# A change to a kernel

A Trainium2 kernel in Tile. Each change is traced through the code before it is run; then its result is given, and at the end why.

## The inputs

From the reference program:

~~~python
kernel_name = 'mk_conv_attn_hybrid_d4_conv_nchw128_9806b4'
~~~

The reference program's inputs, by name, type and shape:

~~~text
x: float32 [4, 128, 64, 64]
L0_conv_w_value: float32 [128, 128]
L0_conv_b_value: float32 [128]
L0_conv_w_off: float32 [128, 256]
L0_conv_b_off: float32 [256]
L0_conv_w_out: float32 [128, 128]
L0_conv_b_out: float32 [128]
L0_conv_bn_gamma: float32 [128]
L0_conv_bn_beta: float32 [128]
L0_conv_bn_mean: float32 [128]
L0_conv_bn_var: float32 [128]
L1_conv_lin1_w: float32 [128, 128]
L1_conv_lin1_b: float32 [128]
L1_conv_dw_w: float32 [128, 1, 3, 3]
L1_conv_dw_b: float32 [128]
L1_conv_fc_in_w: float32 [128, 32]
L1_conv_mam_in_w: float32 [2, 32, 257]
L1_conv_mam_conv_w: float32 [2, 192, 4]
L1_conv_mam_conv_b: float32 [2, 192]
L1_conv_mam_dt_bias: float32 [2, 1]
L1_conv_mam_A_log: float32 [2, 1]
L1_conv_mam_D: float32 [2, 1]
L1_conv_mam_norm_w: float32 [2, 64]
L1_conv_mam_out_w: float32 [2, 64, 32]
L1_conv_fc_out_w: float32 [32, 128]
L1_conv_bn_g: float32 [128]
L1_conv_bn_b: float32 [128]
L1_conv_conv4_w: float32 [128, 128]
L1_conv_conv4_b: float32 [128]
L2_attn_theta_attn: float32 [8]
L2_attn_phi_ffn: float32 [8]
L2_attn_w1: float32 [2048, 8]
L2_attn_b1: float32 [2048]
L2_attn_w2: float32 [128, 2048]
L2_attn_b2: float32 [128]
L2_attn_gamma1: float32 [128]
L2_attn_beta1: float32 [128]
L2_attn_gamma2: float32 [128]
L2_attn_beta2: float32 [128]
L2_ffn_router_w: float32 [128, 8]
L2_ffn_router_b: float32 [8]
L2_ffn_expert_w: float32 [8, 128, 128]
L2_ffn_expert_b: float32 [8, 128]
L3_attn_W1: float32 [256, 16]
L3_attn_b1: float32 [16]
L3_attn_w2: float32 [16, 1]
L3_attn_b2: float32 [1]
L3_ffn_router_w: float32 [128, 8]
L3_ffn_router_b: float32 [8]
L3_ffn_expert_w: float32 [8, 128, 128]
L3_ffn_expert_b: float32 [8, 128]
~~~

## The kernel

This version passes the check below. Parts that the changes do not touch are left out, as marked.

~~~python
from contextlib import ExitStack
import concourse.bass as bass
import concourse.tile as tile
from concourse import mybir
from concourse.masks import make_identity
from concourse._compat import with_exitstack
F32 = mybir.dt.float32
I32 = mybir.dt.int32
F32R = mybir.dt.float32r
AF = mybir.ActivationFunctionType
ALU = mybir.AluOpType
AX = mybir.AxisListType
PSUM = bass.MemoryType.PSUM
DRAM = bass.MemoryType.DRAM
P = 128
NB = 4
# ... lines 17 to 22 left out
G, KP, CG = 8, 9, 16
GK = G * KP
NE = 8
# ... lines 26 to 46 left out
    at, out = 0, {}
# ... lines 48 to 65 left out
class Kernel:
# ... lines 67 to 91 left out
    def layer0(self):
# ... lines 93 to 97 left out
        TG = 4
        NQS = NR // TG
        NO = 27
        M = TG * G
        TW = HW + 2 * E
        NWO = P + NO * G
        with ExitStack() as outer:
            fp = outer.enter_context(tc.tile_pool(name="d0x", bufs=1))
            over = fp.tile([1, 1], I32, name="over")
            with ExitStack() as ctx:
# ... lines 108 to 111 left out
                qp = ctx.enter_context(tc.tile_pool(name="d0q", bufs=2))
# ... lines 113 to 151 left out
                above = cp.tile([P, P], F32, name="above")
# ... lines 153 to 180 left out
                slot = cp.tile([P, NB * NR], F32, name="slot")
# ... lines 182 to 197 left out
                oms = [dram.tile([P, NO * M], F32, name=f"oms{i}") for i in range(NB * NQS)]
# ... lines 199 to 233 left out
                    bn = cp.tile([P, NWO], F32R, name="bn", bufs=2)
                    nc.vector.scalar_tensor_tensor(bn, bs[:, 0], self.ident[:, 1:2], bs[:, 1], ALU.mult, ALU.add)
                    wn = cp.tile([P, NWO], F32, name="wn", bufs=2)
                    nc.vector.tensor_scalar(wn, w, rstd, None, ALU.mult)
                    maps[n] = (wn, bn)
                for _ in statistics(0, nc):
                    pass
                nc = InOrder(tc)
                def stream(n, q):
                    xs = X[:, n * L:(n + 1) * L].rearrange("p (h t x) -> p t h x", h=2, t=NR)
                    return xs[:, TG * q:TG * (q + 1)]
                def tile_order(z):
                    return z.rearrange("p (t h x) -> p t h x", t=TG, h=2)
                def columns(n, q):
                    return slice(n * NR + TG * q, n * NR + TG * (q + 1))
                def tents(om, m, r):
                    D = 2 * r + 1
                    o = om[:, 0:18 * m]
                    tent = wp.tile([P, D, 18 * m], F32, name=f"tent{r}", tag="tent")
                    ab = wp.tile([P, 18 * m], F32, name=f"ab{r}", tag="t0")
                    for d in range(-r, r + 1):
                        if abs(d) == r:
                            k = R2 + r - 1
                            nc.scalar.activation(tent[:, d + r, :], o, AF.Relu, bias=shift[:, k:k + 1],
                                                 scale=float(d // r))
                        else:
                            nc.scalar.activation(ab, o, AF.Abs, bias=shift[:, d + R2:d + R2 + 1])
                            nc.scalar.activation(tent[:, d + r, :], ab, AF.Relu, bias=self.ones[:, 0:1],
                                                 scale=-1.0)
                    return tent
                def near(i):
                    mask = read[i][:, 18 * M:27 * M].rearrange("p (j t g) -> p j t g", j=KP, t=TG)
                    masks = wp.tile([P, KP, TG, G], F32, name="masks")
                    for k in range(TG):
                        nc.scalar.activation(masks[:, :, k, :], mask[:, :, k, :], AF.Copy,
                                             scale=fine[:, i * TG + k:i * TG + k + 1])
                    return masks.rearrange("p j t g -> p (j t g)")
                def weights(mask, tent, wt, m, r):
                    D = 2 * r + 1
                    N = 2 * r + 3
                    ty = tent[:, :, 9 * m:]
                    nc.vector.tensor_tensor(ty, ty, mask.unsqueeze(1).to_broadcast([P, D, 9 * m]), ALU.mult)
                    C = 3 * m
                    Q = wp.tile([P, D, N, C], F32, name=f"Q{r}", tag="Q")
                    def product(out, kx, d0, d1):
                        sh = [P, D, d1 - d0, C]
                        nc.vector.tensor_tensor(
                            out, tent[:, :, 9 * m + kx * C:9 * m + (kx + 1) * C].unsqueeze(2).to_broadcast(sh),
                            tent[:, d0:d1, kx * C:(kx + 1) * C].unsqueeze(1).to_broadcast(sh), ALU.mult)
                    def add(out, a, b):
                        nc.vector.tensor_tensor(out, a, b, ALU.add)
                    product(Q[:, :, 0:D, :], 0, 0, D)
                    product(Q[:, :, D:N, :], 2, D - 2, D)
                    yield
                    t0 = wp.tile([P, D, D, C], F32, name=f"t0{r}", tag="t0")
                    product(t0, 1, 0, D)
                    add(Q[:, :, 1:D + 1, :], Q[:, :, 1:D + 1, :], t0)
                    t1 = wp.tile([P, D, D - 2, C], F32, name=f"t1{r}", tag="t0")
                    product(t1, 2, 0, D - 2)
                    add(Q[:, :, 2:D, :], Q[:, :, 2:D, :], t1)
                    yield
                    wv = wt.rearrange("p s u m -> p u s m")
                    def at(d0, d1, ky):
                        return Q[:, d0:d1, :, ky * m:(ky + 1) * m]
                    nc.scalar.copy(wv[:, 0], at(0, 1, 0)[:, 0])
                    nc.scalar.copy(wv[:, D + 1], at(D - 1, D, 2)[:, 0])
                    add(wv[:, 1:D], at(1, D, 0), at(0, D - 1, 1))
                    add(wv[:, D], at(D - 1, D, 1)[:, 0], at(D - 2, D - 1, 2)[:, 0])
                    add(wv[:, 2:D], wv[:, 2:D], at(0, D - 2, 2))
                    yield
                def which(a):
                    return a // NQS, (a - 1) % NQS
                ordered, mapped, staged, marks, rare = {}, {}, {}, {}, {}
                def order(a):
                    n, q = which(a)
                    xr = qp.tile([P, TG, P], F32, name="xr")
                    nc.scalar.copy(xr.rearrange("p t (h x) -> p t h x", h=2), stream(n, q))
                    ordered[a] = xr
                def project(a, k):
                    n, q = which(a)
# ... lines 314 to 320 stand in the diff
                    nc.tensor.matmul(ps[:, 0:NWO], onesr, bn, start=False, stop=True)
                    mapped[a, k] = ps
                def evict(a, k):
                    n, q = which(a)
                    vb, om = staged[a]
                    ps = mapped.pop((a, k))
                    nc.scalar.copy(om[:, 0:NO, k, :], ps[:, P:NWO].rearrange("p (j g) -> p j g", g=G))
                    nc.scalar.copy(vb[:, k, :], ps[:, 0:P])
                    if k == TG - 1:
                        nc.scalar.copy(om[:, NO], place[:, TG * q:TG * q + TG].unsqueeze(2)
                                       .to_broadcast([P, TG, G]))
                        for h in range(2):
                            y = E + NR * h + TG * q
                            plain.sync.dma_start(tabs[n][E:E + HW, y:y + TG, :], vb[64 * h:64 * h + 64])
                        plain.sync.dma_start(oms[n * NQS + q], om[:, 0:NO].rearrange("p j t g -> p (j t g)"))
                def flags(a):
                    n, q = which(a)
                    om, ts = staged[a][1], columns(n, q)
                    nc.vector.tensor_reduce(wide[:, ts], om[:, 0:18].rearrange("p j t g -> p t j g"),
                                            AX.XY, ALU.max, apply_absolute_value=True)
                    fl = sm.tile([P, TG], F32, name="fl")
                    nc.vector.tensor_scalar(fl, wide[:, ts], float(R), None, ALU.is_gt)
                    nc.scalar.activation(fine[:, ts], fl, AF.Identity, bias=self.ones[:, 0:1], scale=-1.0)
                    k = a % NQS
                    nc.vector.tensor_tensor_scan(cum[:, n, k, 1:TG + 1], self.ones[:, 0:TG], fl,
                                                 cum[:, n, k, 0:1], ALU.mult, ALU.add)
                    nc.vector.tensor_copy(cum[:, n, k + 1, 0:1], cum[:, n, k, TG:TG + 1])
                    marks[a] = fl
                def rank(a):
                    n, q = which(a)
                    fl, k = marks[a], a % NQS
                    ps = pr_.tile([P, 512], F32, name="psr")
                    nc.tensor.matmul(ps[:, 0:1], tri, cum[:, n, k + 1, 0:1], start=True, stop=False)
                    nc.tensor.matmul(ps[:, 0:1], above, cum[:, n, k, 0:1], start=False, stop=True)
                    rk = sm.tile([P, 1], F32, name="rk")
                    nc.scalar.copy(rk, ps[:, 0:1])
                    nc.vector.scalar_tensor_tensor(slot[:, columns(n, q)], cum[:, n, k, 1:TG + 1], rk, fl,
                                                   ALU.add, ALU.mult)
                def onehot(n, q, name, bufs=1):
                    oh = wp.tile([P, TG, P], F32, name=name, bufs=bufs)
                    for k in range(TG):
                        t = n * NR + TG * q + k
                        nc.scalar.activation(oh[:, k, :], count, AF.Abs, bias=slot[:, t:t + 1], scale=-1.0)
                    nc.scalar.activation(oh, oh, AF.Relu, bias=self.ones[:, 0:1], scale=-1.0)
                    return oh
                def collect(a, oh):
                    n, q = which(a)
                    om = staged[a][1]
                    if a % NQS == 0:
                        rare[n] = pc.tile([P, 512], F32, name="rare")
                    for k in range(TG):
                        nc.tensor.matmul(rare[n][:, 0:(NO + 1) * G], oh[:, k, :], om[:, :, k, :],
                                         start=(a % NQS == 0 and k == 0),
                                         stop=(a % NQS == NQS - 1 and k == TG - 1))
                mended = {}
                def exceptions(n):
                    oc = wp.tile([P, NO + 1, G], F32, name="oc")
                    ocf = oc.rearrange("p j g -> p (j g)")
                    nc.scalar.copy(ocf, rare[n][:, 0:(NO + 1) * G])
                    idx = wp.tile([P, W2], I32, name="idx")
                    nc.vector.tensor_scalar(idx, reach, oc[:, NO, 0:1], None, ALU.add)
                    t = tabs[n]
                    runs = bass.AP(t.tensor, t.offset, [[P, TW * TW], [1, P]])
                    wt = wp.tile([P, W2, W2, G], F32, name="wt2")
                    def gather(s):
                        px = qp.tile([P, W2, P], F32, name="px", bufs=2)
                        nc.gpsimd.indirect_dma_start(
                            out=px.rearrange("p u c -> p (u c)"), out_offset=None, in_=runs,
                            in_offset=bass.IndirectOffsetOnAxis(ap=idx[:, s:s + 1], axis=0))
                        return px
                    near_by = [gather(0), gather(1)]
                    yield
                    tent2 = tents(ocf, G, R2)
                    yield
                    yield from weights(ocf[:, 18 * G:27 * G], tent2, wt, G, R2)
                    ps = None
                    for s in range(W2):
                        px = near_by.pop(0)
                        nc.vector.tensor_tensor(
                            px.rearrange("p u (g c) -> p (u g) c", c=CG),
# ... lines 401 to 428 left out
                        plain.sync.dma_start(v[64 * h:64 * h + 64], tabs[n][x:x + HW, y:y + TG + W - 1, :])
                    moved[s] = v
                products, wts, read = {}, {}, {}
                def fetch(i):
                    om = qp.tile([P, NO * M], F32, name="omr")
                    plain.sync.dma_start(om, oms[i])
                    read[i] = om
                def multiply(i, s):
                    pr = qp.tile([P, W, TG * P], F32, name="pr")
                    v = moved[s]
                    v = bass.AP(v.tensor, v.offset, [list(v.ap[0]), [P, W], [CG, M], [1, CG]])
                    nc.vector.tensor_tensor(
                        pr.rearrange("p u (m c) -> p u m c", c=CG), v,
                        wts[i][:, s].unsqueeze(3).to_broadcast([P, W, M, CG]), ALU.mult)
                    products[s] = pr
                    if i + 1 < NB * NQS:
                        move(i + 1, s)
                sums, turned = {}, {}
                def accumulate(i, s):
                    if s == 0:
                        sums[i] = pa.tile([P, TG * P], F32, name="acc")
                    for u in range(W):
                        for k in range(TG):
                            ks = slice(k * P, (k + 1) * P)
                            nc.tensor.matmul(sums[i][:, ks], products[s][:, u, ks], self.ident, is_transpose=True,
                                             start=(s == 0 and u == 0 and k == 0),
                                             stop=(s == W - 1 and u == W - 1), skip_group_check=True)
                def turn(i):
                    aT = qp.tile([P, TG * P], F32, name="aT", bufs=5)
                    nc.scalar.copy(aT, sums[i])
                    turned[i] = aT
                def spread(i, oh):
                    ps = pt.tile([P, TG * P], F32, name="poh", tag="pt")
                    for k in range(TG):
                        nc.tensor.transpose(ps[:, k * P:(k + 1) * P], oh[:, k, :], self.ident)
                    oT = wp.tile([P, TG * P], F32, name="oT", bufs=1)
                    nc.scalar.copy(oT, ps)
                    return oT
                def finish(i, oT):
                    pO = pt.tile([P, TG * P], F32, name="pO", tag="pt")
                    nc.tensor.matmul(pO, w_out, turned[i], start=True, stop=False)
                    nc.tensor.matmul(pO, mended[i // NQS], oT, start=False, stop=True)
                    sl = wp.tile([P, TG * P], F32, name="sl")
                    nc.scalar.activation(sl, pO, AF.Silu, bias=bbi, scale=bsc)
                    return sl
                def settle(i, sl):
                    xs = stream(*divmod(i, NQS))
                    nc.gpsimd.tensor_tensor(xs, xs, tile_order(sl), ALU.add)
                LAST_R = NB * NQS
                ends = {}
                for n in range(NB):
                    for k, qs in ((5, (0, 1)), (6, (2, 3)), (7, (4, 5)), (8, (6, 7))):
                        ends.setdefault(n * NQS + k, []).extend(n * NQS + q for q in qs)
                extra, stat, tent, wgen, mask = None, None, None, None, None
                order(0)
                before = []
                for r in range(-4, LAST_R + 1):
                    if r < 0:
                        ahead = [2 * (r + 4), 2 * (r + 4) + 1]
                    else:
                        ahead = [r + NQS] if r + NQS < NB * NQS else []
                    nxt = ahead[-1] + 1 if ahead else None
                    if r >= 0 and r % NQS == 1 and r < LAST_R:
                        extra = exceptions(r // NQS)
                    if r == -3:
                        stat = statistics(1, nc)
                    if r >= 0 and r % NQS == 3 and r // NQS + 2 < NB:
                        stat = statistics(r // NQS + 2, nc)
                    live = 0 <= r < LAST_R
                    coming = 0 <= r + 1 < LAST_R
                    if coming and r == -1:
                        for s in range(W):
                            move(0, s)
                    if 0 <= r + 2 < LAST_R:
                        fetch(r + 2)
                    if r == -2:
                        tent, mask = tents(read[0], M, R), near(0)
                    if coming:
                        wts[r + 1] = qp.tile([P, W, W, M], F32, name="wt")
                        wgen = weights(mask, tent, wts[r + 1], M, R)
# ... lines 509 to 521 stand in the diff
                            if k + 1 < W:
# ... lines 523 to 537 stand in the diff
                            if k == 0:
                                for a in before:
                                    rank(a)
                                ohs = [onehot(*divmod(i, NQS), "ohs", 2) for i in fins]
                                left = list(zip(fins, ohs))
                                held = None
                            if k == 2:
                                ohc = [onehot(*which(a), "ohc") for a in before]
                            if k == W - 1:
                                for a, oh in zip(before, ohc):
                                    collect(a, oh)
                        if r > 0:
                            if held is not None:
                                settle(held[0], finish(*held))
                                held = None
                            if k > 0 and left:
                                i, oh = left.pop(0)
                                held = i, spread(i, oh)
                        if k == TG - 1 and nxt is not None and nxt < NB * NQS:
                            order(nxt)
                        if k == W - 1:
                            if 0 <= r + 2 < LAST_R and r >= -1:
                                tent, mask = tents(read[r + 2], M, R), near(r + 2)
                            if coming:
                                multiply(r + 1, 0)
                            for a in ahead:
                                flags(a)
                        if extra is not None:
                            next(extra, None)
                    before = ahead
                nc = plain
                m = cp.tile([P, 2], F32, name="m")
                nc.vector.tensor_reduce(m[:, 0:1], wide, AX.X, ALU.max)
                ps = pr_.tile([P, 512], F32, name="psr")
                nc.tensor.matmul(ps[:, 0:NB], self.ones, cum[:, :, NQS, 0], start=True, stop=True)
                nc.vector.tensor_reduce(m[:, 1:2], ps[:, 0:NB], AX.X, ALU.max)
                nc.vector.tensor_scalar(m[:, 0:1], m[:, 0:1], float(R2), None, ALU.is_le)
                nc.vector.tensor_scalar(m[:, 1:2], m[:, 1:2], float(P), None, ALU.is_le)
                nc.vector.tensor_mul(m[:, 0:1], m[:, 0:1], m[:, 1:2])
                pm = pp.tile([P, 512], F32, name="pm", tag="pp")
                nc.tensor.transpose(pm[0:1, 0:P], m[:, 0:1], self.ident)
                mm = cp.tile([1, 1], F32, name="mm")
                nc.vector.tensor_reduce(mm, pm[0:1, 0:P], AX.X, ALU.min)
                nc.vector.tensor_scalar(over, mm, -1.0, 1.0, ALU.mult, ALU.add)
            flag = nc.values_load(over, skip_runtime_bounds_check_because="0 or 1, and only compared")
            with tc.If(flag > 0):
                self.layer0_gather()
    def layer0_gather(self):
        tc, nc, X = self.tc, self.nc, self.X
        for n in range(NB):
            for h in range(2):
                s = slice(n * L + h * L // 2, n * L + (h + 1) * L // 2)
                nc.sync.dma_start(X[:, s], self.ins["x"][n][:, h * L // 2:(h + 1) * L // 2])
        with ExitStack() as ctx:
            cp = ctx.enter_context(tc.tile_pool(name="l0c", bufs=1))
            sm = ctx.enter_context(tc.tile_pool(name="l0s", bufs=2))
            qp = ctx.enter_context(tc.tile_pool(name="l0q", bufs=3))
            gp = ctx.enter_context(tc.tile_pool(name="l0g", bufs=3))
            ip = ctx.enter_context(tc.tile_pool(name="l0i", bufs=1))
            dram = ctx.enter_context(tc.tile_pool(name="l0d", bufs=1, space=DRAM))
            pt = ctx.enter_context(tc.tile_pool(name="l0pt", bufs=3, space=PSUM))
            po = ctx.enter_context(tc.tile_pool(name="l0po", bufs=2, space=PSUM))
            pd = ctx.enter_context(tc.tile_pool(name="l0pd", bufs=1, space=PSUM))
            w_value = self.load(cp, "w_value", [P, P])
            w_off = self.load(cp, "w_off", [P, G * 32])
            w_out = self.load(cp, "w_out", [P, P])
            w_off27 = w_off.rearrange("p (g j) -> p g j", j=32)[:, :, 0:27]
            b_off = self.row("b_off")
            gm = cp.tile([P, P], F32, name="gm")
            gmv = gm.rearrange("p (g c) -> p g c", c=4)
            nc.gpsimd.memset(gm, 0.25)
            nc.gpsimd.affine_select(out=gmv, in_=gmv, compare_op=ALU.is_ge, fill=0.0, base=0,
                                    pattern=[[-4, 32], [0, 4]], channel_multiplier=1)
            nc.gpsimd.affine_select(out=gmv, in_=gmv, compare_op=ALU.is_ge, fill=0.0, base=3,
                                    pattern=[[4, 32], [0, 4]], channel_multiplier=-1)
            bsc = cp.tile([P, 1], F32, name="bsc")
            bbi = cp.tile([P, 1], F32, name="bbi")
            nc.scalar.activation(bsc, self.col("bn0_v"), AF.Sqrt, bias=self.eps5)
            nc.vector.reciprocal(bsc, bsc)
            nc.vector.tensor_mul(bsc, bsc, self.col("bn0_g"))
            nc.vector.tensor_sub(bbi, self.col("b_out"), self.col("bn0_m"))
            nc.vector.tensor_mul(bbi, bbi, bsc)
# ... lines 620 to 630 left out
            by = cp.tile([P, NT, KP], F32, name="by")
# ... lines 632 to 648 left out
            for n in range(NB):
# ... lines 650 to 677 left out
                for b in range(NQ // P):
# ... lines 679 to 684 left out
                    quad = qp.tile([P, G, 4, CG], F32, name="quad")
# ... lines 686 to 692 left out
                for q in range(NT // TQ):
# ... lines 694 to 741 left out
                    for h in range(TQ // 4):
                        pT = pd.tile([P, 512], F32, name="pT", tag="pT")
                        for v in range(4):
# ... lines 745 to 754 left out
                            acc = qp.tile([P, G, CG], F32, name="acc")
# ... lines 756 to 759 left out
                        aT = qp.tile([P, 512], F32, name="aT", bufs=2)
# ... lines 761 to 763 left out
                        sl = qp.tile([P, 512], F32, name="sl", bufs=2)
# ... lines 765 to 768 left out
    def layer1(self, after):
# ... lines 770 to 776 left out
        with ExitStack() as ctx:
# ... lines 778 to 897 left out
            def project(g, j):
                if j == 0:
                    groups[g] = Group()
                    groups[g].tm = gp.tile([P, GS, 384], F32, name="tm", bufs=4)
                    groups[g].u = sp.tile(sh, F32, name="u", bufs=4)
                q = groups[g]
                ps = mm("pstm")
                psv = ps.rearrange("p (d e) -> p d e", d=2)
                for dr in range(2):
                    nc.tensor.matmul(psv[:, dr, 0:193], s4(g, dr, j), wx[:, dr, 64:257], start=True, stop=True)
                q.pt = psv
# ... lines 909 to 1049 left out
            def within(g, j):
                q = groups[g]
                lm = weighted.pop((g, j))
# ... lines 1053 to 1112 left out
            for G in range(-AHEAD, N + 1):
# ... lines 1114 to 1126 left out
                for j in range(GS):
# ... lines 1128 to 1152 left out
                    if first:
                        project(G + 3, j)
# ... lines 1155 to 1243 left out
    def layer2(self):
# ... lines 1245 to 1248 left out
        with ExitStack() as ctx:
# ... lines 1250 to 1326 left out
            def mapped(name, g, dst, t):
                mean, rstd = st.pop((name, g))
# ... lines 1329 to 1349 left out
            def a_less(g):
                k, c = st.pop(("k", g)), st.pop(("c", g))
# ... lines 1352 to 1354 left out
            def a_products(g):
                a, u = st.pop(("a", g)), st["u", g]
# ... lines 1357 to 1360 left out
            def b_norm(g):
                x1 = st["x1", g] = ap.tile([P, GT, P], F32, name="x1", bufs=4)
                mapped("B", g, x1, st.pop(("u", g)))
# ... lines 1364 to 1372 left out
            def b_spread(g):
                q = st.pop(("q", g))
# ... lines 1375 to 1386 left out
            def turned(g, h):
                st["qT", g, h] = sm.tile([P, 512], F32R, name="qT")
                S.copy(st["qT", g, h], st.pop(("pqt", g, h)))
            def fed(g, h):
                st["ff", g, h] = hp.tile([P, 512], F32, name="ff", bufs=2)
                S.activation(st["ff", g, h], st.pop(("pff", g, h)), AF.Identity, bias=self.col("ffn_b2"))
            def turn_back(g, h):
                ff = st.pop(("ff", g, h))
# ... lines 1395 to 1397 left out
            def d_add(g, h):
                x1 = st["x1", g][:, 4 * h:4 * h + 4, :]
                V.tensor_add(x1, x1, st.pop(("ptt", g, h)))
# ... lines 1401 to 1411 left out
            def d_sum(g):
                u, t = st.pop(("u2", g)), stream(g)
                st.pop(("x1", g)), st.pop(("D", g))
# ... lines 1415 to 1436 left out
            def summed(g, h, m):
                if m == 0:
                    st["pff", g, h] = pf.tile([P, 512], F32, name="pff")
                hids = st.pop(("hid", g, h, m))
# ... lines 1441 to 1534 left out
    def moe(self, layer):
# ... lines 1536 to 1539 left out
        with ExitStack() as ctx:
# ... lines 1541 to 1559 left out
            rank = cp.tile([P, NE], F32, name="rank")
            nc.gpsimd.iota(ri, pattern=[[-1, NE]], base=NE, channel_multiplier=0)
            nc.vector.tensor_copy(rank, ri)
# ... lines 1563 to 1588 left out
            def logits(i):
                n, t0 = SIZES[i], first[i]
                nmr, rstd = st.pop(("norm", i))
# ... lines 1592 to 1615 left out
            def gates(i):
                n = SIZES[i]
                vT, lT = st.pop(("logits", i))
# ... lines 1619 to 1643 left out
                for k in range(2):
# ... lines 1645 to 1647 left out
                    nc.vector.tensor_tensor(one, one, rank.unsqueeze(1).to_broadcast(sh), ALU.mult)
# ... lines 1649 to 1795 left out
    def attention(self):
# ... lines 1797 to 1800 left out
        with ExitStack() as outer:
# ... lines 1802 to 1807 left out
            with ExitStack() as ctx:
# ... lines 1809 to 1891 left out
                    t = bp.tile([P, 512], F32, name=f"{to}{k}" + (f"_{q}" if to == "G" else ""),
                                bufs=1 if to == "G" else 3)
# ... lines 1894 to 1899 left out
                    nc.vector.tensor_reduce(top[:, 8 * n + q, (to == "G") * 2 + k:(to == "G") * 2 + k + 1], t,
                                            AX.X, ALU.max)
# ... lines 1902 to 1909 left out
                def products(block, side, again, before, summed):
                    den = num = None
                    now, new = spaces.pop(0), rp.tile([P, 4, 512], F32, name="r", bufs=RB)
# ... lines 1913 to 1918 left out
                    if before is not None:
                        n0, ib0, parts0, end0, cs0, side0, r0 = before
# ... lines 1921 to 2080 left out
                def step(block, parts=()):
# ... lines 2082 to 2085 left out
                    new_held, new_sum, new = products(block, side, again, waiting.pop(), sums.pop())
# ... lines 2087 to 2096 left out
                for n in range(NB):
                    for ib in range(8):
                        todo = list(blocks(ib))
                        for r, parts in enumerate(todo):
                            step((n, ib, parts, r == len(todo) - 1), plan.pop(k, ()))
# ... lines 2102 to 2219 left out
def _lay_out(np, i):
# ... lines 2221 to 2246 left out
    order = np.r_[128:192, 0:128]
    w4 = np.zeros((4, 32, 2, 257), np.float32)
    t4 = np.zeros((4, 32, 2, 192), np.float32)
    for d in range(2):
        for m in range(4):
            w4[m, :, d, 0:192] = w[d][:, 64:256][:, order]
            t4[m, :, d, :] = taps[d][order, 3 - m if d == 0 else m]
# ... lines 2254 to 2286 left out
~~~

## The check

Each version is built for the chip and then run in the instruction-level simulator with its race detector on. The run must end, and the outputs must be finite and agree with the reference within bounds. A version can fail by a data race, a semaphore race, a deadlock, NaN or inf, wrong values, a read of memory that it has not written, or a refusal by the build. The simulator fills memory that was never written with NaN and refuses most reads of bytes that still belong to an earlier tile. Tile gives a tile its slot at its first write; tiles of one tag take their slots in the order in which the code first writes them, while other ready work may be reordered; a deadlock over slots is found when the kernel is built. The race detector takes semaphore waits and drains, with what follows from them, as order. Queue order serves between TensorE's matmuls and transposes, except in the row-tile case below; on another engine it does not order a compute instruction's write after an earlier compute instruction's read, whatever the distance. It also counts as data races, when nothing orders them, two engines on one PSUM bank and 32-partition quadrant, reads included; two matmuls from different row tiles of one tiling mode into one bank and quadrant; and two Pool instructions in which different Q7 cores both read or both write the same 16 partitions, the cores being counted from each operand's start partition. A wait on an engine's compute instruction covers its earlier compute instructions. Most reads of SBUF or PSUM bytes last written under another tensor's name are refused, padding included.

## Change 1, to the kernel above

~~~diff
--- before.py
+++ after.py
@@ -314,7 +314,7 @@
                     wn, bn = maps[n]
                     if k == 0:
                         staged[a] = (qp.tile([P, TG, P], F32, name="vb"),
-                                     qp.tile([P, NO + 1, TG, G], F32, name="omw"))
+                                     qp.tile([P, NO + 1, TG, G], F32, name="omw", bufs=3))
                     vb, om = staged[a]
                     ps = pp.tile([P, 512], F32, name="psp", tag="pp")
                     nc.tensor.matmul(ps[:, 0:NWO], ordered[a][:, k, :], wn, start=True, stop=False)
@@ -509,13 +509,6 @@
                     fins = ends.get(r, [])
                     if 1 <= r <= LAST_R:
                         turn(r - 1)
-                    def gathering():
-                        for a in before:
-                            rank(a)
-                        for a in before:
-                            collect(a, onehot(*which(a), "ohc"))
-                    if r <= 0:
-                        gathering()
                     for k in range(W):
                         if live:
                             accumulate(r, k)
@@ -523,15 +516,28 @@
                                 multiply(r, k + 1)
                         if coming and k < 3:
                             next(wgen)
-                        for a in ahead:
-                            if k and r >= 0:
+                        if r <= 0 and before:
+                            for a in before if k == 0 else ():
+                                rank(a)
+                            if k in (1, 3):
+                                early = onehot(*which(before[k // 2]), "ohc")
+                            if k in (2, 4):
+                                collect(before[k // 2 - 1], early)
+                        if r < 0 and k < TG:
+                            a = ahead[k // 2]
+                            if k % 2 == 0 and a not in ordered:
+                                order(a)
+                            for h in (0, 1):
+                                project(a, 2 * (k % 2) + h)
+                            for h in (0, 1):
+                                evict(a, 2 * (k % 2) + h)
+                        for a in ahead if r >= 0 else ():
+                            if k:
                                 evict(a, k - 1)
                             if k < TG:
                                 if k == 0 and a not in ordered:
                                     order(a)
                                 project(a, k)
-                                if r < 0:
-                                    evict(a, k)
                         if stat is not None:
                             next(stat, None)
                         if r > 0:
~~~

### Trace

1. Diff, hunk by hunk.
 - Hunk 1: tile `omw` in `qp` gets `bufs=3` instead of the pool's 2. Shape [P, 28, 4, 8] F32 is 3584 bytes per partition, so one more slot.
 - Hunk 2: `gathering()` and its call before the k loop for r <= 0 are removed (PSUM `psr` and `rare`, tags `rk`, `ohc`, `slot`).
 - Hunk 3: rank, onehot and collect for r <= 0 move into k = 0..4. For r < 0, project and evict handle one a at a time, two k each. The r >= 0 loop keeps its form.

2. Constants. `w1[..., D + 1]` in `weights` with `wts` [P, W, W, M] gives W = D + 2. `evict(a, k - 1)` must reach 3 at k = 4, so W = 5, which also matches `if k == 0 ... evict` over TG = 4. NQS is NR // TG; the ramp takes two per trip from r = -4 to -1, so indices 0..7, and r = 0 takes `r + NQS`, so NQS = 8.

3. Does the ramp still cover every (a, k)? With r = -4, `ahead` = [0, 1].
 - k = 0: a = 0, project 0, 1, evict 0, 1.
 - k = 1: a = 0, project 2, 3, evict 2, 3, and the k == TG-1 branch in `evict` sends the DMAs.
 - k = 2 and 3 do the same for a = 1; k = 4 does nothing.
 `staged[a]` is made at inner index 0, before any use. At r = -1 the pair is [6, 7]. Each pair appears once, with `mapped.pop` after its own project.

4. Is anything of the gathering lost or doubled? r = -4 has `before = []`, skipped. r = -3: `before` = [0, 1]; k = 0 ranks both, k = 1 makes the one-hot of `before[0]`, k = 2 collects `before[0]`, k = 3 makes `before[1]`'s, k = 4 collects `before[2 - 1]`. r = 0: `before` = [6, 7] in the same way. r = 1 has `before` = [8] and takes the old `r > 0` branch. `early` is set one k before each use. All eight are collected.

5. Does the accumulation in `rare` survive? The start flag falls on a = 0, k = 0 (r = -3, k = 2), the stop on a = 7, k = 3 (r = 0, k = 4). Other matmuls in between, such as those into `psp`, `psr`, `acc`, go to other tiles; two live PSUM tiles never share a bank. A start clears only its own bank, by the Trainium skill's PSUM page. `exceptions(0)` is created at r = 1, after the stop.

6. Does the one-hot read written `slot` columns? `rank` at k = 0 writes `columns(n, q)` through the same `which(a)`, and `onehot` at k = 1 or 3 reads those. `rank` needs `marks[a]` and `cum`, written by `flags` at k = 4 of the trip before. Two `fl` tiles are alive from that k = 4 to the next k = 0, the same span as when `gathering()` ran at the head. The next `flags` is again k = 4.

7. Slots of `omw`, the real question: the old maps now outlive the first new evictions. Trip r = -3: omw0 and omw1 hold slots 0 and 1. k = 0 writes omw2, slot 2, never used. k = 2 first collects a = 0, then `evict(3, 0)` writes omw3 into slot 0. k = 4 collects a = 1, then flags read omw2, omw3. Trip r = -2: k = 0 writes omw4 into slot 1, whose last reader is the collect at k = 4 of the prior trip. r = 0: omw6 and omw7 are live, and omw8 is first written at k = 1 into the slot of omw5, collected at r = -1, k = 4. Three suffice; with two the first eviction would have waited on a collect whose one-hot sits behind it on ScalarE.

8. Tag `ohc`, one buffer: ScalarE at k = 3 waits for the collect at k = 2 on TensorE, earlier in program order. At r = 0 that collect follows `accumulate(0, 2)`, whose product came from `multiply(0, 2)` in k = 1. No wait there points to something later, so no ring.

9. PSUM tag `pp`. Two projects now precede the two evicts. The bufs line of `pp` is left out. With two slots the second project of a pair does not wait for the first one's evict. With one, project of the odd k waits for the even evict on ScalarE, which waits for the even project and, where it first writes `omw` and `vb`, for slots that earlier work frees; that is slower but not circular, as far as the printed lines show. The evict of one bank beside a matmul into the other touches separate banks; a shared slot would be ordered by its release.

10. `xr`, two slots. r = -4: `order(0)` before the loop, `order(1)` at k = 2, then `order(2)` at k = 3 after `project(1, 3)`; it takes the slot of xr0, last read at k = 1. r = -3: `order(3)` at k = 2 takes the slot of xr1, last read at k = 3 of the previous trip. At r = -1, k = 3 orders 8 into the slot of xr6, whose reads ended at k = 1. `vb` closes too: its third tile waits on DMAs of the first.

11. DRAM order. a = 1 holds q = 0 because `which` gives (a - 1) % NQS. `fetch(0)` at r = -2 reads `oms[0]`, written at r = -4. `move(0, s)` at r = -1 needs the neighbouring rows from a = 0, 1, 2, evicted by r = -3. `multiply(0, 0)` at the end of r = -1 moves row group 1, needing a = 3, also r = -3. Evicts stay inside their trip.

12. `maps[1]` for a = 8: `statistics(1, nc)` gets one next per k from r = -3, unchanged, so 15 advances come before `project(8, 0)` as before.

13. Space. Growth is 3584 bytes per partition. The `wp`, `cp` and moved-window allocations are partly left out, so no total can be formed. This is the one open place, as the layer holds X at 64 KiB plus many large tiles.

14. Weighing: indices, accumulation flags and slot lifetimes close. The riskiest new access is `evict(ahead[0], 0)` into `omw` while both previous maps await collection, closed by `bufs=3` together with the collect at k = 2 standing ahead of the second map's first write. The remaining doubt is a refusal for SBUF space. The forecast is a pass.

Verdict before the run: it passes the check (chance of passing: 80 in 100).

### Result

The version passed the check. It also gave the right result on a Trainium2 chip.

## Why change 1 passed

A near version deadlocked:

~~~text
DeadlockException: Deadlock detected!
Tile omw_356 (needed by I-360, InstTensorCopy from kernel.py::62) is waiting for a slot of tag 'omw' (without tag= or offset=, a tile's tag is its name) of pool 'd0q' (bufs=2); all of that tag's slots are held by omw_288, omw_297.
If the tiles on a line above must be live at the same time, raise bufs= for their tag or give some of them another tag.
  line 2284, in kernel: with tile.TileContext(nc) as tc:
~~~

From that version to this one (the hunks that bear on the fault; one other is left out):

~~~diff
--- before.py
+++ after.py
@@ -315,5 +315,5 @@
                     if k == 0:
                         staged[a] = (qp.tile([P, TG, P], F32, name="vb"),
-                                     qp.tile([P, NO + 1, TG, G], F32, name="omw"))
+                                     qp.tile([P, NO + 1, TG, G], F32, name="omw", bufs=3))
                     vb, om = staged[a]
                     ps = pp.tile([P, 512], F32, name="psp", tag="pp")
@@ -518,6 +517,21 @@
                         if coming and k < 3:
                             next(wgen)
-                        for a in ahead:
-                            if k and r >= 0:
+                        if r <= 0 and before:
+                            for a in before if k == 0 else ():
+                                rank(a)
+                            if k in (1, 3):
+                                early = onehot(*which(before[k // 2]), "ohc")
+                            if k in (2, 4):
+                                collect(before[k // 2 - 1], early)
+                        if r < 0 and k < TG:
+                            a = ahead[k // 2]
+                            if k % 2 == 0 and a not in ordered:
+                                order(a)
+                            for h in (0, 1):
+                                project(a, 2 * (k % 2) + h)
+                            for h in (0, 1):
+                                evict(a, 2 * (k % 2) + h)
+                        for a in ahead if r >= 0 else ():
+                            if k:
                                 evict(a, k - 1)
                             if k < TG:
@@ -525,15 +539,6 @@
                                     order(a)
                                 project(a, k)
-                                if r < 0:
-                                    evict(a, k)
                         if stat is not None:
                             next(stat, None)
-                        if r <= 0 and before:
-                            for a in before if k == 0 else ():
-                                rank(a)
-                            if k in (2, 4):
-                                collect(before[k // 2 - 1], early.pop(k - 1))
-                            if k in (1, 3):
-                                early[k] = onehot(*which(before[k // 2]), "ohc")
                         if r > 0:
                             if k == 0:
~~~

The place most easily broken is the ramp trip r = -3. It writes new `omw` tiles while both maps of the trip before still await `collect`. The rule: a tile takes its slot at its first write and keeps it until its last access, which for `omw` is a read.

In the near version, every ramp `a` ran `project` and `evict` at k = 0. The block with `rank`, `onehot` and `collect` came after them. With `bufs=2` both slots were held, so the third map's `nc.scalar.copy` waited. The freeing `collect` needed a `onehot` written later on ScalarE. The message shows this: `omw_356` waits for tag `omw` of `d0q` (`bufs=2`), with the slots held by `omw_288` and `omw_297`. Which maps these are is likely 2, 0 and 1.

Here `bufs=3` gives map 2 a slot at k = 0. Map 3 is first written at k = 2, after `collect(before[k // 2 - 1], early)` has read map 0. Map 4 at r = -2 takes the slot of map 1, collected at r = -3, k = 4. Map 8 takes that of map 5, collected at r = -1, k = 4.

By count, `bufs=3` alone on the near order would still leave four maps wanted at k = 0 (not run). The new order with `bufs=2` would still stall map 2 (not run).

The trace in hindsight. The forecast was right. Step 7 decided it: three slots, with the collect at k = 2 ahead of map 3's first write, and its remark about two slots is what the near run shows. Step 2 misquotes: "`w1[..., D + 1]`" is nowhere in the code, which has `wv[:, D + 1]`; its W = 5 and NQS = 8 stand. Recounted: 28·4·8·4 = 3584 bytes, and 15 advances before `project(8, 0)`. Step 9 (slots of `pp`), step 11 (the rows `move` reads), step 12 (the body of `statistics`) and step 13 (the space total) rested on left-out lines. The build settles that space suffices and that the real `pp` count does not deadlock; the one-slot case of step 9 was not run.

To carry over. When reads that free a tile move later in a software-pipelined trip whose engines are held to program order (here by `InOrder`), count the tiles live at each new first write, and check that the freeing read, with the work it needs on the writer's engine, stands before that write.
